# A change to a kernel

A Trainium2 kernel in raw Bass. Each change is traced through the code before it is run; then its result is given, and at the end why.

## The inputs

From the reference program:

~~~python
kernel_name = 'mk_flamingo_gated_d2_seqx_r4_f7f0a2'
~~~

The reference program's inputs, by name, type and shape:

~~~text
x: float32 [8, 256, 256]
ctx_1024: float32 [8, 120, 256]
mask_Bx1x1xS2_ff0: float32 [8, 1, 1, 120]
g_xattn: float32 [2]
g_ffn: float32 [2]
L0_xattn_Wq: float32 [256, 256]
L0_xattn_bq: float32 [256]
L0_xattn_Wk: float32 [256, 256]
L0_xattn_bk: float32 [256]
L0_xattn_Wv: float32 [256, 256]
L0_xattn_bv: float32 [256]
L0_xattn_Wo: float32 [256, 256]
L0_xattn_bo: float32 [256]
L0_ffn_router_w: float32 [256, 8]
L0_ffn_w_gate: float32 [8, 256, 688]
L0_ffn_w_up: float32 [8, 256, 688]
L0_ffn_w_down: float32 [8, 688, 256]
L1_xattn_Wq: float32 [256, 256]
L1_xattn_bq: float32 [256]
L1_xattn_Wk: float32 [256, 256]
L1_xattn_bk: float32 [256]
L1_xattn_Wv: float32 [256, 256]
L1_xattn_bv: float32 [256]
L1_xattn_Wo: float32 [256, 256]
L1_xattn_bo: float32 [256]
L1_ffn_router_w: float32 [8, 256]
L1_ffn_w1_all: float32 [8, 256, 256]
L1_ffn_w2_all: float32 [8, 256, 256]
~~~

## The kernel

This version passes the check below. Parts that the changes do not touch are left out, as marked.

~~~python
from contextlib import ExitStack
import concourse.bass as bass
from concourse import mybir
F32 = mybir.dt.float32
BF16 = mybir.dt.bfloat16
I32 = mybir.dt.int32
U32 = mybir.dt.uint32
ALU = mybir.AluOpType
ACT = mybir.ActivationFunctionType
X = mybir.AxisListType.X
P = 128
NEG = -1000000000.0
def need(eng, sem, value):
    if not isinstance(value, int) or value > 0:
        eng.wait_ge(sem, value)
def apart(eng, passed, *waits):
    for sem, v in waits:
        need(eng, sem, v)
    if any(not isinstance(v, int) for _, v in waits):
        eng.sem_inc(passed, 1)
def flamingo_kernel(nc, x, ctx_rows, mask, g_xattn, g_ffn, attn_w, attn_b, router_w, experts, out):
    NB, S, D = x.shape
    K = ctx_rows.shape[1]
    H = 16
    DH = D // H
    HP = P // DH
    KT = D // P
    NT = NB * S // P
    QT = S // P
    NE = router_w[0].shape[1]
    TOPK = 2
    CH = 4 * K
    HID = [experts[0][0].shape[2], experts[1][0].shape[2]]
    KD = [-(-h // P) for h in HID]
    MAX_BLOCKS = (NT * P * TOPK + NE * (P - 1)) // P
    REGION = NT * P + P
    UPW = [2 * HID[0], HID[1]]
    EW = [KT * UPW[l] + KD[l] * D for l in range(2)]
    U3 = 3
    assert MAX_BLOCKS % U3 == 0 and QT == 2 and KT == 2
    xs_dram = nc.dram_tensor("xs_dram", [NE * REGION, D], F32, kind="Internal").ap()
    ys_dram = nc.dram_tensor("ys_dram", [MAX_BLOCKS * P, D], F32, kind="Internal").ap()
    es = ExitStack()
    with es:
        def sb(name, shape, dt=F32):
            return es.enter_context(nc.sbuf_tensor(name, shape, dt))
        def sem(name):
            return es.enter_context(nc.semaphore(name))
        x_sb = sb("x_sb", [P, NT, D])
        w_all = sb("w_all", [P, NE * EW[0]])
# ... lines 51 to 62 left out
        kT = sb("kT", [P, KT, K])
# ... lines 64 to 76 left out
        share = sb("share", [P, 3968])
        s_sb = share[:, 0:2 * HP * K].rearrange("p (h n) -> p h n", h=2)
        kbd = share[:, 2 * HP * K:4 * HP * K].rearrange("p (m h k) -> p m h k", m=2, h=HP)
        xg = share[:, 0:768].rearrange("p (u d) -> p u d", u=U3)
        xgT = share[:, 768:1024].rearrange("p (k n) -> p k n", k=KT)
        act_sb = share[:, 1024:1712]
# ... lines 83 to 89 stand in the diff
        mask_hi = share[:, NB * K:NB * K + NB * K // 2].bitcast(BF16).rearrange("p (b k) -> p b k", b=NB)
        spare = (NE - 1) * EW[0] + 2 * H * K
        xn2T = w_all[:, spare:spare + D].rearrange("p (k n) -> p k n", k=KT)
        assert 2 * H * K + D <= EW[0]
        mx = sb("mx", [P, 2, HP])
        st1 = sb("st1", [P, QT, 6])
        mv1 = sb("mv1", [P, QT, 2])
        ve1 = sb("ve1", [P, QT])
        rstd1 = sb("rstd1", [P, QT])
        st2 = sb("st2", [P, QT, 6])
# ... lines 100 to 105 stand in the diff
        rk = share[:, 3888:3904].rearrange("p (t e) -> p t e", t=2)
        prod = share[:, 3904:3936].rearrange("p (t k e) -> p t k e", t=2, k=TOPK)
        idxf = share[:, 3936:3940].rearrange("p (t k) -> p t k", t=2)
        top8 = sb("top8", [P, NT, 8])
        onehot = sb("onehot", [P, NT, TOPK, NE])
        maskb = sb("maskb", [P, 2, NE], BF16)
        cumb = sb("cumb", [P, NE], BF16)
        slotf = sb("slotf", [P, NT, TOPK])
        slot_now = sb("slot_now", [P, 2, TOPK], I32)
        cnt = sb("cnt", [P, NE])
        pad_i = sb("pad_i", [P, NE], I32)
        cmpb = pT[:, :, :].rearrange("p a b -> p (a b)")[:, 0:MAX_BLOCKS * NE]
# ... lines 118 to 130 stand in the diff
        ident = sb("ident", [P, P])
        hmask = sb("hmask", [P, HP])
        tri = sb("tri", [P, P], BF16)
# ... lines 134 to 140 stand in the diff
        mhalf = sb("mhalf", [P, QT])
        ps = es.enter_context(nc.psum_tensor("ps", [P, 8, 512], F32))
        L_x = [sem(f"x_loaded{i}") for i in range(4)]
# ... lines 144 to 146 left out
        L_exp = sem("experts_loaded")
        L_xg = [sem(f"block_loaded{u}") for u in range(U3)]
        D_y = [sem(f"block_stored{u}") for u in range(U3)]
        D_sc = sem("tokens_scattered")
        D_pad = sem("pads_scattered")
        D_ga = sem("results_gathered")
        D_out = [sem(f"out_stored{i}") for i in range(2)]
        C_g = sem("consts_pool")
        C_v = sem("consts_vector")
        C_a = sem("gates_ready")
        p_k, p_xnT, p_q, p_v, p_ctx = (sem(n) for n in ("k_psum", "xn1T_psum", "q_psum", "v_psum", "ctxT_psum"))
        p_s, p_t, p_pv, p_o = (sem(n) for n in ("scores_psum", "probsT_psum", "ctx_chunk_psum", "o_psum"))
        p_x2, p_lg, p_rk = (sem(n) for n in ("xn2T_psum", "logits_psum", "rank_psum"))
        a_k, a_xnT, a_q, a_ctx = (sem(n) for n in ("k_sb_ready", "xn1T_ready", "q_ready", "ctxT_ready"))
        a_t, a_exp, a_rt, a_x2, a_lg = (sem(n) for n in ("probsT_ready", "exp_ready", "rinvT_ready", "xn2T_ready", "logits_ready"))
        d_v, d_max, d_sub, d_c = (sem(n) for n in ("v_ready", "max_ready", "shifted_ready", "cT_ready"))
# ... lines 163 to 167 left out
        d_f = sem("final_route_step")
# ... lines 169 to 171 left out
        d_comb, d_c1, d_yn = (sem(n) for n in ("combined", "combine_step", "gather_index_ready"))
        g_kbd, g_ve2, g_rs2, g_ve1, g_rs1, g_vp = (sem(n) for n in (
            "kbd_ready", "vareps2", "rstd2_ready", "vareps1", "rstd1_ready", "vpad_ready"))
        f_cnt = sem("count_psum")
        f_exp = sem("top_exp_ready")
        b_x, b_up, b_h, b_hT, b_y = (sem(n) for n in ("blkT_psum", "up_psum", "h_used", "hT_psum", "y_psum"))
# ... lines 178 to 183 stand in the diff
        def run_steps(eng, l, step):
            step(-1, False, True, True, False)
            step(0, True, True, True, False)
            step(1, True, True, True, True)
            with eng.Fori(2, NB - 2) as b:
                step(b, True, True, True, True)
            step(NB - 2, True, True, False, True)
            step(NB - 1, True, False, False, True)
            step(NB, False, False, False, True)
        def run_blocks(eng, l, step):
            for j in range(U3 + 1):
                step(j, j % U3, (j - 1) // U3, j == 0, False)
            with eng.Fori(1, (MAX_BLOCKS - U3) // U3) as i:
                for u in range(U3):
                    step(U3 * i + (1 + u), (1 + u) % U3, i, False, False)
            for j in (MAX_BLOCKS - 2, MAX_BLOCKS - 1):
# ... lines 200 to 205 stand in the diff
            def load_ctx(l, b):
                sp.dma_start(ctx_sb[0:K, :], ctx_rows[b % NB if isinstance(b, int) else b, :, :]).then_inc(L_ctx, 16)
            def load_att(l):
                for i in (1, 0, 2, 3):
                    sp.dma_start(w_att[:, i, :, :], attn_w[l][i].rearrange("(k p) n -> p k n", p=P)).then_inc(L_w, 16)
            sp.dma_start(x_sb[:, 0:2, :], xv[:, 0:2, :]).then_inc(L_x[0], 16)
            sp.dma_start(ctx_sb[0:K, :], ctx_rows[0, :, :]).then_inc(L_ctx, 16)
            load_att(0)
            for l in range(2):
                q_b, k_b, v_b, o_b = attn_b[l]
                sp.dma_start(bq[:, l, :], q_b).then_inc(L_small, 16)
                sp.dma_start(bk[:, l, :], k_b).then_inc(L_small, 16)
                sp.dma_start(bv[:, l, :], v_b.unsqueeze(0).to_broadcast([P, D])).then_inc(L_small, 16)
                sp.dma_start(bo[:, l, :], o_b.unsqueeze(0).to_broadcast([P, D])).then_inc(L_small, 16)
                sp.dma_start(wr[:, l, :, :], router_w[l].rearrange("(k p) n -> p k n", p=P)).then_inc(L_small, 16)
            sp.dma_start(mask_bc, mask.unsqueeze(0).to_broadcast([P, NB, K])).then_inc(L_small, 16)
            sp.dma_start(gates[:, 0:2], g_xattn.unsqueeze(0).to_broadcast([P, 2])).then_inc(L_small, 16)
            sp.dma_start(gates[:, 2:4], g_ffn.unsqueeze(0).to_broadcast([P, 2])).then_inc(L_small, 16)
# ... lines 224 to 229 stand in the diff
                sp.wait_ge(p_ctx, NB * (l + 1))
                if l == 0:
# ... lines 232 to 237 stand in the diff
                def load_block(j, u):
                    J = MAX_BLOCKS * l + j
                    if not (isinstance(j, int) and j < U3):
# ... lines 241 to 258 stand in the diff
                sp.dma_start(ov[:, b, :, :], x_sb[:, 2 * b:2 * b + 2, :]).then_inc(D_out[b % 2], 16)
            sp.wait_ge(D_out[0], 16 * NB // 2)
            sp.wait_ge(D_out[1], 16 * NB // 2)
        @block.gpsimd
        def _(g):
            g.memset(ident[:], 0.0).then_inc(C_g, 1)
            g.memset(hmask[:], 1.0).then_inc(C_g, 1)
# ... lines 266 to 272 left out
            g.affine_select(out=hmask[:], in_=hmask[:], compare_op=ALU.is_ge, fill=0.0, base=0,
                            pattern=[[-DH, HP]], channel_multiplier=1).then_inc(C_g, 1)
            g.wait_ge(C_g, 8)
            g.affine_select(out=hmask[:], in_=hmask[:], compare_op=ALU.is_ge, fill=0.0, base=DH - 1,
                            pattern=[[DH, HP]], channel_multiplier=-1).then_inc(C_g, 1)
            g.affine_select(out=tri[:], in_=tri[:], compare_op=ALU.is_ge, fill=0.0, base=-1,
                            pattern=[[1, P]], channel_multiplier=-1).then_inc(C_g, 1)
            g.affine_select(out=lower[:], in_=lower[:], compare_op=ALU.is_ge, fill=0.0, base=-1,
                            pattern=[[1, NE], [-1, NE]], channel_multiplier=0).then_inc(C_g, 1)
            def ramp(t, n, step, base, per):
                return g.iota(t, pattern=[[step, n]], base=base, channel_multiplier=per,
# ... lines 284 to 290 stand in the diff
            def rstd(mv, ve, out_, ready, s_ve, v_ve, s_out):
                g.tensor_scalar(ve, mv, 1e-5, None, ALU.add).then_inc(s_ve, 1)
                g.wait_ge(s_ve, v_ve)
                g.tensor_tensor(out_, ve, ready, ALU.pow).then_inc(s_out, 1)
            for l in range(2):
                def ln1_rstd(B):
                    apart(g, g_passed, (d_mv1, 2 * B + 2))
                    rstd(mv1[:, :, 1], ve1[:], rstd1[:], mhalf[:], g_ve1, B + 1, g_rs1)
                def add_bias(B, b):
                    g.wait_ge(d_xn1, B + 1)
                    xb = x_sb[:, bass.ds(2 * b, 2), :]
                    g.tensor_tensor(xb, xb, bo[:, l, :].unsqueeze(1).to_broadcast([P, QT, D]), ALU.add).then_inc(g_bias, 1)
                def gather(B):
                    apart(g, g_passed, (d_yn, B + 1))
                    for t in range(2):
                        for k in range(TOPK):
                            g.indirect_dma_start(yg[:, 0, t, k, :], None, ys_dram,
                                                 bass.IndirectOffsetOnAxis(ap=ynow[:, t, k:k + 1], axis=0)
                                                 ).then_inc(D_ga, 16)
                def ln2_rstd(U, qt):
                    apart(g, g_passed, (d_mv2, U + 1))
                    rstd(mv2[:, qt, 1:2], ve2[:, qt:qt + 1], rstd2[:, qt:qt + 1], mhalf[:, 0:1], g_ve2, U + 1, g_rs2)
                if l == 1:
# ... lines 314 to 336 stand in the diff
                            for k in range(TOPK):
                                g.indirect_dma_start(xs_dram, bass.IndirectOffsetOnAxis(ap=slot_now[:, t, k:k + 1], axis=0),
                                                     kept[:, t, :], None).then_inc(D_sc, 16)
                    if nxt:
                        apart(g, g_passed, (d_v, B + 2), (p_pv, 8 * B + 8 if cur else 0))
                        for s in range(2):
                            i = g.tensor_copy(v_pad[0:K, s::2, s * DH:(s + 1) * DH],
                                              v_tmp[0:K, :].rearrange("p (g s d) -> p s g d", s=2, d=DH)[:, s, :, :])
                        i.then_inc(g_vp, 1)
                    if nn:
                        add_bias(B + 2, b + 2)
# ... lines 348 to 391 stand in the diff
                    if not (isinstance(B, int) and B == 0):
                        a.wait_ge(p_v, B)
                    a.copy(ctxT[:, :, :], ps[:, 7, 0:KT * K].rearrange("p (k n) -> p k n", k=KT)).then_inc(a_ctx, 1)
                def t_evac(U, c):
                    a.wait_ge(p_t, 4 * U + c + 1)
                    need(a, p_pv, 4 * U + c - 1)
                    a.copy(pT[0:K, c % 2, :], ps[0:K, 4 + c % 2, :]).then_inc(a_t, 1)
                def exp(U, qt, h):
                    a.wait_ge(d_sub, 2 * U + h + 1)
                    need(a, p_t, 4 * U - 4)
                    a.activation(p_buf[:, qt, h * HP * K:(h + 1) * HP * K], s_sb[:, h, :], ACT.Exp).then_inc(a_exp, 1)
# ... lines 403 to 410 left out
                def spread(U, qt):
                    a.wait_ge(d_ri, 2 * U + 2)
                    need(a, p_rt, U)
                    a.copy(rinv16[:, :, :], rinv[:, qt, :].unsqueeze(2).to_broadcast([P, H, DH])).then_inc(a_re, 1)
# ... lines 415 to 418 left out
                ctx_evac(NB * l)
                def step(b, cur, nxt, nn, prev):
                    B = NB * l + b
                    U = 2 * B
                    if cur:
                        t_evac(U, 0)
                        t_evac(U, 1)
                    if nxt:
                        a.wait_ge(p_k, B + 2)
                        need(a, g_kbd, B + 1)
# ... lines 429 to 434 stand in the diff
                    if nxt:
                        a.wait_ge(p_xnT, B + 2)
                        need(a, p_q, B + 1)
                        a.copy(xn1T[:, :, :], ps[:, 7, :].rearrange("p (k n) -> p k n", k=KT)).then_inc(a_xnT, 1)
                    if cur:
                        t_evac(U, 3)
                        exp(U + 1, 1, 1)
                    if nxt:
                        a.wait_ge(p_q, B + 2)
                        need(a, p_s, 4 * B + 4)
# ... lines 445 to 448 left out
                    if cur:
                        rt_evac(U)
                    if prev:
                        x2_evac(U - 1)
                        lg_evac(U - 1, B - 1, 1)
                    if nxt:
                        exp(U + 2, 0, 0)
                    if cur:
                        t_evac(U + 1, 0)
# ... lines 458 to 464 stand in the diff
                    if nxt:
                        exp(U + 2, 0, 1)
                    if cur:
# ... lines 468 to 470 left out
                    if nxt:
                        exp(U + 3, 1, 0)
                run_steps(a, l, step)
# ... lines 474 to 480 stand in the diff
                    J = MAX_BLOCKS * l + j
                    nq = len(UP[l]) // 2 or 1
# ... lines 483 to 487 left out
                    else:
                        a.wait_ge(b_up, 4 * MAX_BLOCKS + j + 1)
                        a.wait_ge(e_h, 2 * MAX_BLOCKS + j)
                        a.activation(act_sb[:, 0:HID[1]], ps[:, 0, 0:HID[1]], ACT.Relu).then_inc(e_act, 1)
                    a.wait_ge(b_hT, 2 * j + 1 if l == 0 else 2 * MAX_BLOCKS + j + 1)
                    need(a, b_y, J)
# ... lines 494 to 502 stand in the diff
            v.wait_ge(L_small, 16 * NSMALL)
            v.tensor_scalar(mask_bc, mask_bc, NEG, None, ALU.mult).then_inc(C_v, 1)
            v.memset(mask3[:], 0.0).then_inc(C_v, 1)
            v.wait_ge(C_a, 2)
            for l in range(2):
                v.tensor_scalar(bo[:, l, :], bo[:, l, :], tg[:, l:l + 1], None, ALU.mult).then_inc(C_v, 1)
# ... lines 509 to 516 left out
            for l in range(2):
                F = 22 * l
                def ln1_stats(B, b, loaded=None):
                    if loaded is not None:
                        v.wait_ge(loaded, 16)
                    for t in range(2):
                        v.bn_stats(st1[:, t, :], x_sb[:, 2 * b + t, :] if isinstance(b, int) else
                                   x_sb[:, bass.ds(2 * b + t, 1), :]).then_inc(d_st1, 1)
                    for t in range(2):
                        apart(v, d_passed, (d_st1, 2 * B + t + 1))
                        v.bn_aggr(mv1[:, t, :], st1[:, t, :]).then_inc(d_mv1, 1)
                def ln1_apply(B, b):
                    v.wait_ge(g_rs1, B + 1)
                    v.wait_ge(d_mv1, 2 * B + 2)
                    need(v, p_xnT, B)
                    for t in range(2):
# ... lines 533 to 539 stand in the diff
                            if k:
# ... lines 541 to 547 stand in the diff
                    v.tensor_copy(ynow[:, :, :], yslot[:, bass.ds(2 * b, 2), :]).then_inc(d_yn, 1)
                def shift(U, h):
                    v.wait_ge(p_s, 2 * U + h + 1)
                    sps = ps[:, 2 * h:2 * h + 2, 0:CH].rearrange("p c (h k) -> p c h k", h=4)
                    s4 = s_sb[:, h, :].rearrange("p (c h k) -> p c h k", c=2, h=4)
                    m4 = mx[:, h, :].rearrange("p (c h) -> p c h", c=2)
                    need(v, a_exp, 2 * U + h - 1)
                    v.tensor_reduce(m4, sps, X, ALU.max).then_inc(d_max, 1)
                    v.wait_ge(d_max, 2 * U + h + 1)
                    v.tensor_tensor(s4, sps, m4.unsqueeze(3).to_broadcast([P, 2, 4, K]),
                                    ALU.subtract).then_inc(d_sub, 1)
                def totals(U, qt, h):
                    v.wait_ge(a_exp, 2 * U + h + 1)
                    hs = slice(h * HP, (h + 1) * HP)
                    v.tensor_reduce(rsum[:, qt, hs], p_buf[:, qt, h * HP * K:(h + 1) * HP * K]
                                    .rearrange("p (h k) -> p h k", h=HP), X, ALU.add).then_inc(d_sum, 1)
# ... lines 564 to 566 left out
                def divide(U):
# ... lines 568 to 570 left out
                    v.tensor_tensor(cT[:, :, :], ps[:, 6, 0:KT * P].rearrange("p (k q) -> p k q", k=KT), rT[:, :, :],
                                    ALU.mult).then_inc(d_c, 1)
                def residual(U, T, B, qt):
                    v.wait_ge(p_o, U + 1)
                    v.wait_ge(g_bias, B + 1)
                    xt = x_sb[:, bass.ds(T, 1), :]
                    v.scalar_tensor_tensor(out=xt, in0=ps[:, 7, 0:D].unsqueeze(1), scalar=tg[:, l:l + 1], in1=xt,
                                           op0=ALU.mult, op1=ALU.add).then_inc(d_o, 1)
                    apart(v, d_passed, (d_o, U + 1))
                    v.bn_stats(st2[:, qt, :], xt).then_inc(d_st2, 1)
# ... lines 581 to 586 left out
                def ln2_apply(U, T, B, qt):
# ... lines 588 to 592 left out
                    v.tensor_scalar(xn2[:, qt:qt + 1, :], x_sb[:, bass.ds(T, 1), :], mv2[:, qt, 0:1], rstd2[:, qt:qt + 1],
                                    ALU.subtract, ALU.mult).then_inc(d_xn2, 1)
                def route1(B, b):
# ... lines 596 to 601 left out
                    v.tensor_copy(top8[:, bass.ds(2 * b, 2), :], topnow[:, :, :]).then_inc(d_r1, 1)
                    v.wait_ge(d_r1, 7 * B + 5)
                    v.tensor_copy(idxf[:, :, :], idx8[:, :, 0:TOPK]).then_inc(d_r1, 1)
                    v.wait_ge(d_r1, 7 * B + 6)
                    oh = onehot[:, bass.ds(2 * b, 2), :, :]
                    v.tensor_tensor(oh, iota8[:, :].unsqueeze(1).unsqueeze(1).to_broadcast([P, 2, TOPK, NE]),
                                    idxf[:, :, :].unsqueeze(3).to_broadcast([P, 2, TOPK, NE]), ALU.is_equal).then_inc(d_r1, 1)
# ... lines 609 to 611 left out
                    v.tensor_tensor(maskb[:, :, :], oh[:, :, 0, :], oh[:, :, 1, :], ALU.add).then_inc(d_mask, 1)
                def route2(B, b):
                    v.wait_ge(p_rk, B + 1)
                    v.tensor_tensor(rk[:, :, :], ps[:, 7, 0:2 * NE].rearrange("p (t e) -> p t e", t=2),
                                    eR[:, :].unsqueeze(1).to_broadcast([P, 2, NE]), ALU.add).then_inc(d_rk, 1)
                    v.wait_ge(d_rk, B + 1)
                    v.tensor_tensor(prod[:, :, :, :], onehot[:, bass.ds(2 * b, 2), :, :],
                                    rk[:, :, :].unsqueeze(2).to_broadcast([P, 2, TOPK, NE]), ALU.mult).then_inc(d_r2, 1)
                    v.tensor_tensor(cumb[:, :], cumb[:, :], maskb[:, 0, :], ALU.add).then_inc(d_cum, 1)
                    v.wait_ge(d_r2, 2 * B + 1)
                    v.tensor_reduce(slotf[:, bass.ds(2 * b, 2), :], prod[:, :, :, :], X, ALU.add).then_inc(d_r2, 1)
                    v.wait_ge(d_cum, 2 * B + 1)
                    v.tensor_tensor(cumb[:, :], cumb[:, :], maskb[:, 1, :], ALU.add).then_inc(d_cum, 1)
                    apart(v, d_passed, (d_r2, 2 * B + 2), (D_sc, 64 * B))
                    v.tensor_copy(slot_now[:, :, :], slotf[:, bass.ds(2 * b, 2), :]).then_inc(d_slot, 1)
                def value_bias(B):
                    v.wait_ge(p_v, B + 1)
                    need(v, g_vp, B)
                    v.tensor_tensor(v_tmp[0:K, :], ps[0:K, 7, 0:D], bv[0:K, l, :], ALU.add).then_inc(d_v, 1)
                if l == 1:
                    next_index(0, 0)
                    combine(0, 0)
                    v.wait_ge(d_comb, 2)
                ln1_stats(NB * l, 0, L_x[0] if l == 0 else None)
                ln1_apply(NB * l, 0)
                def step(b, cur, nxt, nn, prev):
                    B = NB * l + b
                    U = 2 * B
                    if nn and l == 1:
                        next_index(b + 2, b + 2)
                    if cur:
                        totals(U + 1, 1, 0)
                        totals(U + 1, 1, 1)
                    if prev:
# ... lines 646 to 653 stand in the diff
                    if cur:
                        residual(U, 2 * b, B, 0)
                    if nxt:
                        shift(U + 2, 1)
                    if cur:
                        ln2_apply(U, 2 * b, B, 0)
                    if nn:
                        if l == 1:
                            combine(b + 2, b + 2)
                            apart(v, d_passed, (d_comb, 2 * (b + 2) + 2))
                        if l == 0 and not cur:
                            v.wait_ge(L_x[1], 16)
                        if l == 0 and cur and not prev:
                            v.wait_ge(L_x[2], 16)
                            v.wait_ge(L_x[3], 16)
                        ln1_stats(B + 2, b + 2)
                    if prev:
                        route2(B - 1, b - 1)
                    if nn:
                        ln1_apply(B + 2, b + 2)
# ... lines 674 to 682 stand in the diff
                        shift(U + 3, 1)
                    if cur:
                        ln2_apply(U + 1, 2 * b + 1, B, 1)
                run_steps(v, l, step)
                bc = lambda t, n: t.unsqueeze(1).to_broadcast([P, n, NE])
                v.wait_ge(d_r1, 7 * NB * (l + 1))
                v.tensor_copy(zsum[:, :], top8[:, :, 0]).then_inc(d_tm, 1)
# ... lines 690 to 696 stand in the diff
                v.wait_ge(d_f, F + 3)
                v.tensor_reduce(nb[:, :], c16, X, ALU.add).then_inc(d_f, 1)
                v.wait_ge(d_f, F + 4)
                c8 = cmpb[:, 0:NE * NE].rearrange("p (e f) -> p e f", e=NE)
                v.tensor_tensor(c8, lower[:, :, :], bc(nb[:, :], NE), ALU.mult).then_inc(d_f, 1)
                v.wait_ge(d_f, F + 5)
                v.tensor_reduce(sbk[:, :], c8, X, ALU.add).then_inc(d_f, 1)
                v.wait_ge(d_f, F + 6)
                v.tensor_scalar(tot1[:, :], nb[:, NE - 1:NE], sbk[:, NE - 1:NE], -1.0, ALU.add, ALU.add).then_inc(d_f, 1)
                v.wait_ge(d_f, F + 7)
                v.tensor_scalar(jc[:, :], jrow[:, :], tot1[:, 0:1], None, ALU.min).then_inc(d_f, 1)
                v.wait_ge(d_f, F + 8)
# ... lines 709 to 711 left out
                v.wait_ge(d_f, F + 9)
                v.tensor_reduce(be[:, :], cj, X, ALU.add).then_inc(d_f, 1)
                v.wait_ge(d_f, F + 10)
                v.tensor_tensor(cj, cj, bc(sbk[:, :], MAX_BLOCKS), ALU.mult).then_inc(d_f, 1)
                v.wait_ge(d_f, F + 11)
                v.tensor_reduce(sbx[:, :], cj, X, ALU.max).then_inc(d_f, 1)
                v.wait_ge(d_f, F + 12)
                v.tensor_tensor(jc[:, :], jc[:, :], sbx[:, :], ALU.subtract).then_inc(d_f, 1)
                v.wait_ge(d_f, F + 13)
                v.tensor_scalar(jc[:, :], jc[:, :], float(P), -float(REGION), ALU.mult, ALU.add).then_inc(d_f, 1)
                v.wait_ge(d_f, F + 14)
                v.scalar_tensor_tensor(out=xrow_i[:, :], in0=be[:, :], scalar=float(REGION), in1=jc[:, :],
                                       op0=ALU.mult, op1=ALU.add).then_inc(d_f, 1)
                v.tensor_scalar(woff_i[:, :], be[:, :], float(EW[l]), -float(EW[l]), ALU.mult, ALU.add).then_inc(d_f, 1)
                v.wait_ge(d_tm, l + 1)
                v.tensor_tensor(top8[:, :, :], top8[:, :, :], zsum[:, :].unsqueeze(2).to_broadcast([P, NT, 8]),
                                ALU.subtract).then_inc(d_f, 1)
                v.scalar_tensor_tensor(out=yoff[:, :], in0=sbk[:, :], scalar=float(P), in1=eR[:, :],
                                       op0=ALU.mult, op1=ALU.subtract).then_inc(d_f, 1)
                v.wait_ge(d_f, F + 18)
                c32 = cmpb[:, 0:NT * TOPK * NE].rearrange("p (n e) -> p n e", e=NE)
                v.tensor_tensor(c32, onehot[:, :, :, :].rearrange("p t k e -> p (t k) e"), bc(yoff[:, :], NT * TOPK),
                                ALU.mult).then_inc(d_f, 1)
                v.wait_ge(d_f, F + 19)
                v.tensor_reduce(yslot[:, :, :].rearrange("p t k -> p (t k)"), c32, X, ALU.add).then_inc(d_f, 1)
# ... lines 737 to 742 stand in the diff
                        x_evac(J, j)
                    if l == 0:
                        for q in range(2):
# ... lines 746 to 748 left out
                            v.tensor_tensor(h_sb[:, 344 * q:344 * q + 344], act_sb[:, 344 * q:344 * q + 344],
                                            ps[:, 2 * q + 1, 0:344], ALU.mult).then_inc(e_h, 1)
                    else:
                        v.wait_ge(e_act, 2 * MAX_BLOCKS + j + 1)
                        v.wait_ge(b_hT, 2 * MAX_BLOCKS + j)
                        v.tensor_tensor(h_sb[:, 0:HID[1]], act_sb[:, 0:HID[1]], act_sb[:, 0:HID[1]], ALU.mult).then_inc(e_h, 1)
# ... lines 755 to 766 left out
                def x_evac(J, j):
                    v.wait_ge(b_x, J + 1)
                    need(v, b_up, 4 * j if l == 0 else 4 * MAX_BLOCKS + j)
                    v.tensor_copy(xgT[:, :, :], ps[:, 7, 0:KT * P].rearrange("p (k n) -> p k n", k=KT)).then_inc(e_x, 1)
                def y_evac(J, u, i):
                    v.wait_ge(b_y, J + 1)
                    need(v, D_y[u], 16 * i + 16 * (MAX_BLOCKS // U3) * l)
                    v.tensor_copy(y_sb[:, u, :], ps[:, 6, 0:D]).then_inc(e_y, 1)
                v.wait_ge(f_exp, l + 1)
                e01 = top8[:, :, 0:TOPK]
                v.tensor_reduce(zsum[:, :], top8[:, :, :], X, ALU.add).then_inc(C_v, 1)
                v.tensor_tensor(wcomb[:, :, 0], top8[:, :, 0], top8[:, :, 1], ALU.add).then_inc(C_v, 1)
                v.wait_ge(C_v, 5 + 6 * l + 2)
                v.scalar_tensor_tensor(out=zsum[:, :], in0=zsum[:, :], scalar=1e-6 if l == 0 else 0.0, in1=wcomb[:, :, 0],
                                       op0=ALU.mult, op1=ALU.add).then_inc(C_v, 1)
                v.wait_ge(C_v, 5 + 6 * l + 3)
                v.reciprocal(zsum[:, :], zsum[:, :]).then_inc(C_v, 1)
                v.wait_ge(C_v, 5 + 6 * l + 4)
                v.tensor_scalar(zsum[:, :], zsum[:, :], tg[:, 2 + l:3 + l], None, ALU.mult).then_inc(C_v, 1)
                v.wait_ge(C_v, 5 + 6 * l + 5)
# ... lines 787 to 796 stand in the diff
            for l in range(2):
                def ctx_t(B):
                    t.wait_ge(L_ctx, 16 * (B + 1))
                    for k in range(KT):
                        i = t.transpose(ps[:, 7, k * K:(k + 1) * K], ctx_sb[0:K, k * P:(k + 1) * P], ident[0:K, 0:K])
                    i.then_inc(p_ctx, 1)
                def k_proj(B):
                    t.wait_ge(a_ctx, B + 1)
                    need(t, d_o, 2 * B - 2)
                    for m in range(KT):
                        for k in range(KT):
                            i = t.matmul(ps[:, 7, m * K:(m + 1) * K], w_att[:, 1, k, m * P:(m + 1) * P], ctxT[:, k, :],
                                         start=(k == 0), stop=(k == KT - 1))
                    i.then_inc(p_k, 1)
                def x_t(B):
                    t.wait_ge(d_xn1, B + 1)
                    t.wait_ge(a_k, B + 1)
# ... lines 814 to 824 left out
                def v_proj(B):
                    for k in range(KT):
                        i = t.matmul(ps[0:K, 7, 0:D], ctxT[:, k, :], w_att[:, 2, k, :], start=(k == 0), stop=(k == KT - 1))
                    i.then_inc(p_v, 1)
                def score(b, U, qt, c):
# ... lines 830 to 837 left out
                    if c % 2 == 1:
                        i.then_inc(p_s, 1)
# ... lines 840 to 888 left out
                if l == 1:
                    t.wait_ge(e_x, MAX_BLOCKS)
                    t.wait_ge(e_y, MAX_BLOCKS)
                t.wait_ge(L_w, 64 * (l + 1))
                t.wait_ge(d_m, 9)
                ctx_t(NB * l)
                def step(b, cur, nxt, nn, prev):
                    B = NB * l + b
                    U = 2 * B
                    if cur:
                        probs_t(U, 0, 0)
                        probs_t(U, 0, 1)
# ... lines 901 to 906 stand in the diff
                    if nxt:
                        x_t(B + 1)
                    if cur:
                        probs_t(U, 0, 3)
                        values(U, B, 2)
                    if nxt:
                        q_proj(B + 1)
                    if cur:
                        values(U, B, 3)
                        rinv_t(U)
                    if nxt:
                        t.wait_ge(a_q, B + 2)
                    if prev:
                        x2_t(U - 1, 1)
                    if nxt:
                        t.wait_ge(g_kbd, B + 2)
                        score(b + 1, U + 2, 0, 0)
                    if prev:
                        route(U - 1)
                    if nxt:
# ... lines 927 to 934 stand in the diff
                    if cur:
                        out_proj(U)
                        probs_t(U + 1, 1, 0)
                        probs_t(U + 1, 1, 1)
# ... lines 939 to 945 stand in the diff
                        probs_t(U + 1, 1, 3)
                        values(U + 1, B, 2)
                    if nn:
                        t.wait_ge(a_ctx, B + 3)
                    if prev:
                        ranks(B - 1)
                    if cur:
                        values(U + 1, B, 3)
                        rinv_t(U + 1)
                    if nxt:
# ... lines 956 to 971 left out
                t.wait_ge(d_cum, 2 * NB * (l + 1))
                t.wait_ge(d_rk, NB * (l + 1))
                t.matmul(ps[:, 7, 0:NE], ones[:, :], cumb[:, :], start=True, stop=True).then_inc(f_cnt, 1)
                t.wait_ge(d_f, 16 + 22 * l)
                t.wait_ge(L_exp, 16 * (4 * NE if l == 0 else 4 * NE + 2 * NE))
                def block_t(j, u, i):
                    J = MAX_BLOCKS * l + j
                    t.wait_ge(L_xg[u], 16 * i + (16 + 16 * (MAX_BLOCKS // U3) * l))
# ... lines 980 to 983 left out
                def up(j):
                    J = MAX_BLOCKS * l + j
                    off = t.value_load(woff_i[0:1, bass.ds(j, 1)], min_val=0, max_val=(NE - 1) * EW[l])
                    t.wait_ge(e_x, J + 1)
# ... lines 988 to 1009 left out
                def down(j):
                    J = MAX_BLOCKS * l + j
                    off = t.value_load(woff_i[0:1, bass.ds(j, 1)], min_val=0, max_val=(NE - 1) * EW[l])
                    t.wait_ge(e_hT, J + 1)
# ... lines 1014 to 1019 left out
                    i.then_inc(b_y, 1)
# ... lines 1021 to 1031 left out
def kernel(**inputs):
# ... lines 1033 to 1037 left out
    def dram(name, a):
        a = np.ascontiguousarray(a)
        arrays[name] = a
        return nc.dram_tensor(name, a.shape, mybir.dt.from_np(a.dtype), kind="ExternalInput").ap()
    I = {k: np.asarray(v) for k, v in inputs.items()}
    attn_w, attn_b, router_w, experts = [], [], [], []
# ... lines 1044 to 1049 left out
    experts = [[dram("gate0", I["L0_ffn_w_gate"]), dram("up0", I["L0_ffn_w_up"]), dram("down0", I["L0_ffn_w_down"])],
# ... lines 1051 to 1059 left out
~~~

## The check

Each version is built for the chip and then run in the instruction-level simulator with its race detector on. The run must end, and the outputs must be finite and agree with the reference within bounds. A version can fail by a data race, a semaphore race, a deadlock, NaN or inf, wrong values, a read of memory that it has not written, or a refusal by the build. The simulator fills memory that was never written with NaN and refuses most reads of bytes that still belong to an earlier tile. The race detector takes semaphore waits and drains, with what follows from them, as order. Queue order serves between TensorE's matmuls and transposes, except in the row-tile case below; on another engine it does not order a compute instruction's write after an earlier compute instruction's read, whatever the distance. It also counts as data races, when nothing orders them, two engines on one PSUM bank and 32-partition quadrant, reads included; two matmuls from different row tiles of one tiling mode into one bank and quadrant; and two Pool instructions in which different Q7 cores both read or both write the same 16 partitions, the cores being counted from each operand's start partition. A wait on an engine's compute instruction covers its earlier compute instructions. Most reads of SBUF or PSUM bytes last written under another tensor's name are refused, padding included.

## Change 1, to the kernel above

~~~diff
--- before.py
+++ after.py
@@ -83,7 +83,7 @@
         h_sb = share[:, 1712:2400]
         hT = share[:, 2400:3168].rearrange("p (c n) -> p c n", c=6)
         y_sb = share[:, 3168:3936].rearrange("p (u d) -> p u d", u=U3)
-        zrow = y_sb[:, U3 - 1, :]
+        zrow = y_sb[:, 1, :]
         p_buf = w_all[:, (NE - 1) * EW[0]:(NE - 1) * EW[0] + 2 * H * K].rearrange("p (q n) -> p q n", q=2)
         yg = w_all[:, NE * EW[1]:NE * EW[1] + NB * QT * TOPK * D].rearrange("p (b t k d) -> p b t k d", b=NB, t=QT, k=TOPK)
         mask_bc = share[:, 0:NB * K].rearrange("p (b k) -> p b k", b=NB)
@@ -100,6 +100,7 @@
         mv2 = sb("mv2", [P, QT, 2])
         ve2 = sb("ve2", [P, QT])
         rstd2 = sb("rstd2", [P, QT])
+        jc, be, sbx = (share[:, 2048 + n * MAX_BLOCKS:2048 + (n + 1) * MAX_BLOCKS] for n in range(3))
         logits = share[:, 3840:3856].rearrange("p (t e) -> p t e", t=2)
         topnow = share[:, 3856:3872].rearrange("p (t e) -> p t e", t=2)
         idx8 = share[:, 3872:3888].bitcast(U32).rearrange("p (t e) -> p t e", t=2)
@@ -118,13 +119,11 @@
         nb = sb("nb", [P, NE])
         sbk = sb("sbk", [P, NE])
         tot1 = sb("tot1", [P, 1])
-        jc = sb("jc", [P, MAX_BLOCKS])
-        be = sb("be", [P, MAX_BLOCKS])
-        sbx = sb("sbx", [P, MAX_BLOCKS])
         xrow_i = sb("xrow_i", [P, MAX_BLOCKS], I32)
         woff_i = sb("woff_i", [P, MAX_BLOCKS], I32)
         yoff = sb("yoff", [P, NE])
         yslot = sb("yslot", [P, NT, TOPK])
+        yslot_i = sb("yslot_i", [P, NT, TOPK], I32)
         ynow = sb("ynow", [P, 2, TOPK], I32)
         zsum = sb("zsum", [P, NT])
         wcomb = sb("wcomb", [P, NT, TOPK])
@@ -134,7 +133,6 @@
         ones = sb("ones", [P, P], BF16)
         iota8 = sb("iota8", [P, NE])
         eR = sb("eR", [P, NE])
-        padbase = sb("padbase", [P, NE])
         thr = sb("thr", [P, NT])
         jrow = sb("jrow", [P, MAX_BLOCKS])
         lower = sb("lower", [P, NE, NE])
@@ -178,6 +176,7 @@
         e_x, e_act, e_hT, e_hTv, e_y, e_h = (sem(n) for n in ("blkT_ready", "act_ready", "hT_ready_a", "hT_ready_v", "y_ready", "h_ready"))
         g_z = sem("zeros_ready")
         g_bias = sem("bias_added")
+        d_yi = sem("last_indices_ready")
         g_passed, d_passed = sem("pool_passed"), sem("vector_passed")
         block = es.enter_context(nc.Block())
         NSMALL = 2 * 5 + 3
@@ -200,6 +199,20 @@
                 step(j, j % U3, (j - 1) // U3, False, j == MAX_BLOCKS - 1)
         UP = [[(0, 0, 344), (1, HID[0], 344), (2, 344, 344), (3, HID[0] + 344, 344)], [(0, 0, HID[1])]]
         DOWN = [[(c, min(P, HID[l] - c * P)) for c in range(KD[l])] for l in range(2)]
+        def load_experts(eng, l, es_):
+            base = [w_all[:, e * EW[l]:(e + 1) * EW[l]] for e in range(NE)]
+            for e in es_:
+                ups, down = experts[l][:-1], experts[l][-1]
+                for i, w in enumerate(ups):
+                    dst = base[e][:, 0:KT * UPW[l]].rearrange("p (k n) -> p k n", k=KT)
+                    eng.dma_start(dst[:, :, i * HID[l]:(i + 1) * HID[l]],
+                                w[e, :, :].rearrange("(k p) n -> p k n", p=P)).then_inc(L_exp, 16)
+                full = HID[l] // P
+                dst = base[e][:, KT * UPW[l]:].rearrange("p (c n) -> p c n", c=KD[l])
+                eng.dma_start(dst[:, 0:full, :],
+                            down[e, 0:full * P, :].rearrange("(c p) n -> p c n", p=P)).then_inc(L_exp, 16)
+                if HID[l] % P:
+                    eng.dma_start(dst[0:HID[l] % P, full, :], down[e, full * P:, :]).then_inc(L_exp, 16)
         @block.sync
         def _(sp):
             xv = x.rearrange("b (t p) d -> p (b t) d", p=P)
@@ -224,6 +237,9 @@
             for i, (a, z) in enumerate(((2, 4), (4, 8), (8, 16))):
                 sp.dma_start(x_sb[:, a:z, :], xv[:, a:z, :]).then_inc(L_x[i + 1], 16)
             for l in range(2):
+                if l == 1:
+                    sp.wait_ge(b_y, MAX_BLOCKS)
+                    load_experts(sp, 1, range(NE))
                 with sp.Fori(1, NB) as b:
                     sp.wait_ge(p_ctx, NB * l + b)
                     sp.dma_start(ctx_sb[0:K, :], ctx_rows[bass.ds(b, 1), :, :].rearrange("b k d -> (b k) d")).then_inc(L_ctx, 16)
@@ -232,6 +248,11 @@
                     sp.dma_start(ctx_sb[0:K, :], ctx_rows[0, :, :]).then_inc(L_ctx, 16)
                     sp.wait_ge(p_o, NT)
                     load_att(1)
+                sp.wait_ge(d_f, 2 + 22 * l)
+                sp.wait_ge(g_z, l + 1)
+                for e in range(NE):
+                    row = sp.value_load(pad_i[0:1, e:e + 1], min_val=0, max_val=NE * REGION - P)
+                    sp.dma_start(xs_dram[bass.ds(row, P), :], zrow).then_inc(D_pad, 16)
                 sp.wait_ge(D_sc, 16 * TOPK * NT * (l + 1))
                 sp.wait_ge(D_pad, 16 * NE * (l + 1))
                 sp.wait_ge(d_f, 16 + 22 * l)
@@ -241,18 +262,11 @@
                         sp.wait_ge(b_x, J - U3 + 1)
                     row = sp.value_load(xrow_i[0:1, bass.ds(j, 1)], min_val=0, max_val=NE * REGION - P)
                     sp.dma_start(xg[:, u, :], xs_dram[bass.ds(row, P), :]).then_inc(L_xg[u], 16)
-                def store_block(j, u):
-                    J = MAX_BLOCKS * l + j
-                    sp.wait_ge(e_y, J + 1)
-                    sp.dma_start(ys_dram[bass.ds(j * P, P), :], y_sb[:, u, :]).then_inc(D_y[u], 16)
                 for j in range(U3):
                     load_block(j, j)
                 with sp.Fori(1, MAX_BLOCKS // U3) as i:
                     for u in range(U3):
                         load_block(U3 * i + u, u)
-                        store_block(U3 * i + (u - U3), u)
-                for j in range(MAX_BLOCKS - U3, MAX_BLOCKS):
-                    store_block(j, j % U3)
             ov = out.rearrange("b (t p) d -> p b t d", p=P)
             for b in range(NB):
                 sp.wait_ge(d_comb, NT + 2 * (b + 1))
@@ -284,7 +298,6 @@
                               allow_small_or_imprecise_dtypes=True)
             ramp(iota8[:], NE, 1, 0, 0)
             ramp(eR[:], NE, REGION, 0, 0)
-            ramp(padbase[:], NE, REGION, 0, 1)
             ramp(thr[:], NT, P, 0, 0).then_inc(C_g, 1)
             ramp(jrow[:], MAX_BLOCKS, 1, 0, 0).then_inc(C_g, 1)
             g.memset(v_pad[:], 0.0).then_inc(C_g, 1)
@@ -314,23 +327,29 @@
                     for u in range(U3):
                         g.wait_ge(D_y[u], 16 * MAX_BLOCKS // U3)
                     gather(0)
+                def keys(B, cur):
+                    g.wait_ge(a_k, B + 1)
+                    if cur:
+                        g.wait_ge(p_s, 4 * B)
+                    g.tensor_tensor(kbd, kT[:, :, :].unsqueeze(2).to_broadcast([P, KT, HP, K]),
+                                    hmask[:, :].unsqueeze(1).unsqueeze(3).to_broadcast([P, KT, HP, K]),
+                                    ALU.mult).then_inc(g_kbd, 1)
+                keys(NB * l, False)
                 ln1_rstd(NB * l)
                 add_bias(NB * l, 0)
                 def step(b, cur, nxt, nn, prev):
                     B = NB * l + b
-                    if nxt:
-                        g.wait_ge(a_k, B + 2)
-                        if cur:
-                            g.wait_ge(p_s, 4 * B + 4)
-                        g.tensor_tensor(kbd, kT[:, :, :].unsqueeze(2).to_broadcast([P, KT, HP, K]),
-                                        hmask[:, :].unsqueeze(1).unsqueeze(3).to_broadcast([P, KT, HP, K]),
-                                        ALU.mult).then_inc(g_kbd, 1)
+                    if nxt and cur:
+                        keys(B + 1, cur)
                     if nn and l == 1:
                         gather(b + 2)
                     if cur:
                         ln2_rstd(2 * B, 0)
                     if nn:
                         ln1_rstd(B + 2)
+                    if prev and not cur:
+                        g.wait_ge(p_s, 4 * NB * (l + 1))
+                        g.memset(zrow, 0.0).then_inc(g_z, 1)
                     if prev:
                         apart(g, g_passed, (d_keep, B), (d_slot, B))
                         for t in range(2):
@@ -348,44 +367,30 @@
                     if cur:
                         ln2_rstd(2 * B + 1, 1)
                 run_steps(g, l, step)
-                g.wait_ge(d_f, 2 + 22 * l)
-                g.memset(zrow, 0.0).then_inc(g_z, 1)
-                g.wait_ge(g_z, l + 1)
-                for e in range(NE):
-                    g.indirect_dma_start(xs_dram, bass.IndirectOffsetOnAxis(ap=pad_i[:, e:e + 1], axis=0),
-                                         zrow, None).then_inc(D_pad, 16)
+                def store(j, u):
+                    g.wait_ge(e_y, MAX_BLOCKS * l + j + 1)
+                    g.dma_start(ys_dram[bass.ds(j * P, P), :], y_sb[:, u, :]).then_inc(D_y[u], 16)
+                with g.Fori(0, MAX_BLOCKS // U3) as i:
+                    for u in range(U3):
+                        store(U3 * i + u, u)
             for u in range(U3):
                 g.wait_ge(D_y[u], 2 * 16 * MAX_BLOCKS // U3)
-            with g.Fori(0, NB) as b:
-                apart(g, g_passed, (d_yn, b + (NB + 1)))
+            g.wait_ge(d_yi, 1)
+            for b in range(NB):
                 for t in range(2):
                     for k in range(TOPK):
-                        g.indirect_dma_start(yg[:, 0, t, k, :], None, ys_dram,
-                                             bass.IndirectOffsetOnAxis(ap=ynow[:, t, k:k + 1], axis=0)
+                        g.indirect_dma_start(yg[:, b, t, k, :], None, ys_dram,
+                                             bass.IndirectOffsetOnAxis(ap=yslot_i[:, 2 * b + t, k:k + 1], axis=0)
                                              ).then_inc(D_ga, 16)
         @block.scalar
         def _(a):
-            def load_experts(l, es_):
-                base = [w_all[:, e * EW[l]:(e + 1) * EW[l]] for e in range(NE)]
-                for e in es_:
-                    ups, down = experts[l][:-1], experts[l][-1]
-                    for i, w in enumerate(ups):
-                        dst = base[e][:, 0:KT * UPW[l]].rearrange("p (k n) -> p k n", k=KT)
-                        a.dma_start(dst[:, :, i * HID[l]:(i + 1) * HID[l]],
-                                    w[e, :, :].rearrange("(k p) n -> p k n", p=P)).then_inc(L_exp, 16)
-                    full = HID[l] // P
-                    dst = base[e][:, KT * UPW[l]:].rearrange("p (c n) -> p c n", c=KD[l])
-                    a.dma_start(dst[:, 0:full, :],
-                                down[e, 0:full * P, :].rearrange("(c p) n -> p c n", p=P)).then_inc(L_exp, 16)
-                    if HID[l] % P:
-                        a.dma_start(dst[0:HID[l] % P, full, :], down[e, full * P:, :]).then_inc(L_exp, 16)
             a.wait_ge(L_small, 16 * NSMALL)
             a.activation(tg[:, :], gates[:, :], ACT.Tanh).then_inc(C_a, 1)
             a.mul(bq4[:, :, :], bq[:, :, :], 0.25).then_inc(C_a, 1)
             a.wait_ge(C_a, 2)
             a.wait_ge(L_w, 64)
             a.wait_ge(L_x[0], 16)
-            load_experts(0, range(NE - 1))
+            load_experts(a, 0, range(NE - 1))
             for l in range(2):
                 def ctx_evac(B):
                     a.wait_ge(p_ctx, B + 1)
@@ -429,6 +434,8 @@
                         for m in range(KT):
                             i = a.activation(kT[:, m, :], ps[:, 7, m * K:(m + 1) * K], ACT.Identity, bias=bk[:, l, m:m + 1])
                         i.then_inc(a_k, 1)
+                    if nn and not cur:
+                        ctx_evac(B + 2)
                     if cur:
                         t_evac(U, 2)
                         spread(U, 0)
@@ -458,7 +465,7 @@
                         t_evac(U + 1, 1)
                         spread(U + 1, 1)
                         t_evac(U + 1, 2)
-                    if nn:
+                    if nn and cur:
                         ctx_evac(B + 2)
                     if cur:
                         t_evac(U + 1, 3)
@@ -474,7 +481,7 @@
                 if l == 0:
                     a.wait_ge(p_t, 4 * NT)
                     a.wait_ge(p_lg, NT)
-                    load_experts(0, [NE - 1])
+                    load_experts(a, 0, [NE - 1])
                 a.wait_ge(d_f, 17 + 22 * l)
                 a.activation(top8[:, :, :], top8[:, :, :], ACT.Exp).then_inc(f_exp, 1)
                 def blk(j, u, i, first, last):
@@ -494,9 +501,6 @@
                     n = min(4, KD[l])
                     a.copy(hT[:, 0:n, :], ps[:, 4, 0:n * P].rearrange("p (c n) -> p c n", c=n)).then_inc(e_hT, 1)
                 run_blocks(a, l, blk)
-                if l == 0:
-                    a.wait_ge(b_y, MAX_BLOCKS)
-                    load_experts(1, range(NE))
         @block.vector
         def _(v):
             v.memset(cumb[:], 0.0).then_inc(C_v, 1)
@@ -533,7 +537,7 @@
                         i = v.tensor_scalar(xn1[:, t:t + 1, :], x_sb[:, bass.ds(2 * b + t, 1), :], mv1[:, t, 0:1],
                                             rstd1[:, t:t + 1], ALU.subtract, ALU.mult)
                     i.then_inc(d_xn1, 1)
-                def combine(B, b):
+                def combine(B, b, gb=0):
                     v.wait_ge(D_ga, 64 * (B + 1))
                     for k in range(TOPK):
                         for t in range(2):
@@ -541,7 +545,7 @@
                                 v.wait_ge(d_c1, 2 * B + t + 1)
                             xt = x_sb[:, bass.ds(2 * b + t, 1), :]
                             v.scalar_tensor_tensor(
-                                out=xt, in0=yg[:, 0, t, k:k + 1, :], scalar=wcomb[:, bass.ds(2 * b + t, 1), k:k + 1].rearrange("p a b -> p (a b)"),
+                                out=xt, in0=yg[:, gb, t, k:k + 1, :], scalar=wcomb[:, bass.ds(2 * b + t, 1), k:k + 1].rearrange("p a b -> p (a b)"),
                                 in1=xt, op0=ALU.mult, op1=ALU.add).then_inc(d_comb if k else d_c1, 1)
                 def next_index(B, b):
                     apart(v, d_passed, (D_ga, 64 * B))
@@ -646,8 +650,11 @@
                         keep(B - 1)
                     if cur:
                         divide(U)
+                    if nxt and not cur:
+                        value_bias(B + 1)
                     if nxt:
                         shift(U + 2, 0)
+                    if nxt and cur:
                         value_bias(B + 1)
                     if prev:
                         route1(B - 1, b - 1)
@@ -674,9 +681,9 @@
                     if cur:
                         divide(U + 1)
                     if nxt:
+                        shift(U + 3, 0)
                         totals(U + 2, 0, 0)
                         totals(U + 2, 0, 1)
-                        shift(U + 3, 0)
                     if cur:
                         residual(U + 1, 2 * b + 1, B, 1)
                     if nxt:
@@ -690,7 +697,7 @@
                 v.wait_ge(f_cnt, l + 1)
                 v.tensor_copy(cnt[:, :], ps[:, 7, 0:NE]).then_inc(d_f, 1)
                 v.wait_ge(d_f, F + 1)
-                v.tensor_tensor(pad_i[:, :], cnt[:, :], padbase[:, :], ALU.add).then_inc(d_f, 1)
+                v.tensor_tensor(pad_i[:, :], cnt[:, :], eR[:, :], ALU.add).then_inc(d_f, 1)
                 c16 = cmpb[:, 0:NE * NT].rearrange("p (e t) -> p e t", e=NE)
                 v.tensor_tensor(c16, cnt[:, :].unsqueeze(2).to_broadcast([P, NE, NT]),
                                 thr[:, :].unsqueeze(1).to_broadcast([P, NE, NT]), ALU.is_gt).then_inc(d_f, 1)
@@ -737,6 +744,9 @@
                 v.wait_ge(d_f, F + 20)
                 v.tensor_tensor(yslot[:, :, :], yslot[:, :, :], slotf[:, :, :], ALU.add).then_inc(d_f, 1)
                 v.memset(cumb[:], 0.0).then_inc(d_f, 1)
+                if l == 1:
+                    v.wait_ge(d_f, F + 21)
+                    v.tensor_copy(yslot_i[:, :, :], yslot[:, :, :]).then_inc(d_yi, 1)
                 def blk(j, u, i, first, last):
                     J = MAX_BLOCKS * l + j
                     if first:
@@ -787,10 +797,8 @@
                 v.tensor_tensor(wcomb[:, :, :], e01, zsum[:, :].unsqueeze(2).to_broadcast([P, NT, TOPK]), ALU.mult).then_inc(C_v, 1)
                 v.wait_ge(C_v, 5 + 6 * l + 6)
                 run_blocks(v, l, blk)
-            with v.Fori(0, NB) as b:
-                apart(v, d_passed, (D_ga, 64 * b + 64 * NB))
-                v.tensor_copy(ynow[:, :, :], yslot[:, bass.ds(2 * b, 2), :]).then_inc(d_yn, 1)
-                combine(b + NB, b)
+            for b in range(NB):
+                combine(b + NB, b, b)
         @block.tensor
         def _(t):
             t.wait_ge(C_g, 14)
@@ -901,6 +909,12 @@
                         values(U, B, 0)
                     if nxt:
                         k_proj(B + 1)
+                    if nxt and not cur:
+                        t.wait_ge(a_k, B + 2)
+                        v_proj(B + 1)
+                        t.wait_ge(d_v, B + 2)
+                        ctx_t(B + 2)
+                        t.wait_ge(a_ctx, B + 3)
                     if cur:
                         probs_t(U, 0, 2)
                         values(U, B, 1)
@@ -927,8 +941,9 @@
                         score(b + 1, U + 2, 0, 1)
                     if prev:
                         t.wait_ge(a_lg, U)
-                    if nxt:
+                    if nxt and cur:
                         v_proj(B + 1)
+                    if nxt:
                         score(b + 1, U + 2, 0, 2)
                         score(b + 1, U + 2, 0, 3)
                         t.wait_ge(d_v, B + 2)
@@ -939,7 +954,7 @@
                         values(U + 1, B, 0)
                         probs_t(U + 1, 1, 2)
                         t.wait_ge(d_o, U + 1)
-                    if nn:
+                    if nn and cur:
                         ctx_t(B + 2)
                     if cur:
                         values(U + 1, B, 1)
~~~

### Trace

1. Hunks in order.
- `zrow` moves to `y_sb[:, 1, :]` (share 3424:3680).
- `jc, be, sbx` move into share from 2048.
- `yslot_i` is added and `padbase` removed. Semaphore `d_yi` is added.
- `load_experts` takes an engine. The layer-1 load moves to sync.
- The pad writes move to sync as plain DMAs.
- The block stores move to Pool.
- The first `keys` moves before the steps. The `zrow` memset moves into step NB.
- The final gathers become 32 unrolled DMAs into `yg[:, b]`.
- Scalar, Vector and TensorE change their first-step order (`ctx_evac`, `value_bias`, `v_proj`, `ctx_t`).
- `shift(U + 3, 0)` precedes the totals.
- `pad_i` adds `eR`.
- The final combine is unrolled with `gb`.

2. Sizes. D=256, NB=8, NT=16 and NE=8, so MAX_BLOCKS = (4096+1016)//128 = 39. HID[0] is 688, so EW[0] = 2·1376 + 6·256 = 4288. REGION is 2176.

3. Does `zrow` hit live data? Layer 0 has no earlier use of slot 1 as `y_sb`, and for the `kbd` bytes there Pool's memset waits `p_s` at 4·NB·(l+1), which covers the last scores. For layer 1, Pool waited for `D_y[u]` at 16·13 before its steps, so the old stores have landed. Sync reads it after `g_z` reaches l+1. `y_evac` overwrites it only after `b_y`, which follows `L_xg`, which follows sync's wait on `D_pad`. Closed.

4. Are the pad rows the same? Before, partition p wrote row cnt + REGION·e + p. Now the start is cnt + REGION·e and 128 rows follow, which are the same rows. The largest start is 7·2176+2048 = 17280, and the bound NE·REGION−P is also 17280. Scatter rows are ranks below cnt, hence disjoint from the pads even while the last scatters fly. `pad_i` is I32 and is the second `d_f` increment, which sync's wait at 2+22l covers. The removed `padbase` ramp carried no increment, so `C_g` still reaches 14.

5. `jc`, `be` and `sbx` at 2048:2165 overlap `h_sb` (1712:2400). Their last readers are `xrow_i` and `woff_i`, increments 15 and 16. Vector waits for F+18 before any h write. For layer 1, `f_cnt` comes from TensorE after its layer-0 reads of h. With K = 120 from the input list, `kbd` (1920:3840) overlaps them too. The last scores precede `f_cnt` on TensorE in any case, and the next `kbd` comes after the blocks. Closed.

6. Does the first step deadlock? Take l=0, B=-1. TensorE runs `k_proj(0)`, and Scalar raises `a_k` to 1. Pool's `keys(0)` needs only that, and `k_proj` comes before `x_t`, so nothing on the way to `a_k` 1 waits on Pool's rstd. TensorE then runs `v_proj(0)`, and Vector runs `value_bias(0)` before `shift`, raising `d_v` to 1. `ctx_t(1)` needs L_ctx 32, which sync issues after p_ctx ≥ 1. `ctx_evac(1)` waits p_ctx 2 and p_v 1, both reachable, and raises a_ctx to 2. Bank 7 passes along a_k, d_v and a_ctx. For l=1 the `keys(8)` wait a_k 9 follows e_x and e_y of 39, which Pool's stores already allowed. No cycle.

7. `keys(8)` writes over old `h_sb`, `hT` and `y_sb` columns. TensorE's `e_y` wait means Vector finished with them, TensorE itself read `h_sb` and `hT` earlier, and Pool has waited `D_y` for the stores of `y_sb`. Closed.

8. `shift(U+3, 0)` before the totals: it needs a_exp 2(U+3)-1 = 2U+5, which is exactly `exp(U + 2, 0, 0)`. The totals read `p_buf` of the other qt. Closed.

9. The layer-1 expert load on sync waits b_y 39, so all layer-0 weight reads are done. HID[1] ≤ 512 gives EW[1] ≤ 2048, so `yg` ends by 16384+8192 = 24576, below `p_buf` at 30016. TensorE waits for the full `L_exp` total. Closed.

10. Stores on Pool: each waits e_y, and `y_evac` waits on the per-slot `D_y[u]` before reuse, so one store per semaphore is in flight. Closed.

11. `yslot_i` is copied after d_f F+21, which is the `yslot` add, and Pool waits `d_yi` 1. The indices are I32 `[P,1]`. Closed.

12. Final gathers: which increments meet each `D_ga` wait? In layer 1 the gathers bring D_ga to 8·64 = 512, with one group in flight, because `next_index` waits `(D_ga, 64 * B)` before releasing `ynow`. The old tail kept this with `(D_ga, 64 * b + 64 * NB)`. Both that wait and `d_yn` are gone.

13. Now Pool issues 4 gathers for b=0, 4 for b=1, up to 32 in all, each `.then_inc(D_ga, 16)`, with no wait between groups. Vector's `combine(8, 0, 0)` waits `v.wait_ge(D_ga, 64 * (B + 1))` = 576, which is 64 above 512. With 32 DMAs in flight, 512 increments are pending and any 64 satisfy it. Under b=3 the wait is 768, with 256 of 512 pending. Only b=7, waiting 1024, is the full total.

14. Does queue order on Pool help? The Trainium skill's DMA page says that DMAs in flight on one semaphore can meet a threshold through a later DMA's early engine completions, and asks for a semaphore per in-flight slot. It also says that sharing a queue does not order completion. Nothing else orders a gather of b=0 before Vector's read of `yg[:, 0]`. Of the other shared semaphores printed, `L_w`, `L_small`, `L_exp`, `D_pad`, and `D_sc` at its end, are waited at totals, while `L_x` is split per load. The suspicion stands.

15. The separate `yg[:, b]` slots remove the write-after-read hazard, but not the ambiguous partial waits.

16. Weighing: the reordered first steps, pad rows and overlays close. The partial waits on `D_ga` with eight groups in flight can be met by different increments on every schedule. A read of `yg` before it lands is the consequence, but the semaphore race is the fault at the wait itself. The forecast is a semaphore race, the remaining doubt being whether the detector treats one Pool queue's completions as ordered.

Verdict before the run: it fails with a semaphore race (chance of passing: 14 in 100).

### Result

The version failed with a semaphore race.

~~~text
SemaphoreRace: DVE (I-4467) waits for semaphore $116 results_gathered >= 576, which can be met by Pool (I-1230) (incremented it to 528), Pool (I-1233) (incremented it to 544), Pool (I-1236) (incremented it to 560), Pool (I-1239) (incremented it to 576) and also by Pool (I-1272) (incremented it to 752), Pool (I-1275) (incremented it to 768), Pool (I-1278) (incremented it to 784), Pool (I-1281) (incremented it to 800): on hardware the wait may pass after either.
~~~

## Trying a fix

Steps 12 to 14 found this: Vector's wait for `results_gathered` at 576 belongs to `combine(8, 0, 0)`; Pool's increments to 528 through 576 are group 0, those to 752 through 800 a later group. Each final group needs its own semaphore, keeping the eight in flight together.

~~~diff
--- before.py
+++ after.py
@@ -149,4 +149,5 @@
         D_pad = sem("pads_scattered")
         D_ga = sem("results_gathered")
+        D_gf = [sem(f"last_gathered{b}") for b in range(NB)]
         D_out = [sem(f"out_stored{i}") for i in range(2)]
         C_g = sem("consts_pool")
@@ -382,5 +383,5 @@
                         g.indirect_dma_start(yg[:, b, t, k, :], None, ys_dram,
                                              bass.IndirectOffsetOnAxis(ap=yslot_i[:, 2 * b + t, k:k + 1], axis=0)
-                                             ).then_inc(D_ga, 16)
+                                             ).then_inc(D_gf[b], 16)
         @block.scalar
         def _(a):
@@ -538,6 +539,9 @@
                                             rstd1[:, t:t + 1], ALU.subtract, ALU.mult)
                     i.then_inc(d_xn1, 1)
-                def combine(B, b, gb=0):
-                    v.wait_ge(D_ga, 64 * (B + 1))
+                def combine(B, b, gb=0, landed=None):
+                    if landed is None:
+                        v.wait_ge(D_ga, 64 * (B + 1))
+                    else:
+                        v.wait_ge(landed, 64)
                     for k in range(TOPK):
                         for t in range(2):
@@ -799,5 +803,5 @@
                 run_blocks(v, l, blk)
             for b in range(NB):
-                combine(b + NB, b, b)
+                combine(b + NB, b, b, D_gf[b])
         @block.tensor
         def _(t):
~~~

Each final group has exactly four gathers, so its semaphore can reach 64 only when all four have landed, and no other group can raise it. `D_ga` keeps the 512 of layer 1, one group in flight. The eight added semaphores should fit the 256 on the core, of which some are reserved, though some declarations are left out. The larger doubt is a second fault in the reordered first steps or the overlays, hidden by the first; the trace's closures on them hold when recounted. Chance of passing: 83 in 100.

The patched version passed the check.

The run confirms that the patch clears the reported race and shows no second fault; the patched version was not run on a chip. It cures the fault: the eight groups may still fly together, and no overlap or part of the change is given up. The first cause calls the increments "to 752 through 800 a later group"; they belong to two, two gathers of b=3 and two of b=4. No other printed place needs mending.

## Why change 1 failed

Vector's wait at 576 counts the increments of group 0, but increments of later groups can meet it too. It is a race because those are ordered neither after the wait nor after the increments that it counts; an increment ordered after either would be safe. In the starting kernel the removed `apart(v, d_passed, (D_ga, 64 * b + 64 * NB))` and Pool's wait on `d_yn` kept one group in flight.

A chip would be exposed: the Trainium skill's page on DMA bandwidth and descriptors says that later DMAs' early engine completions can fill a shared count, and reports stale reads on trn2. This kernel's case on a chip is not run.

The trace in hindsight. The forecast was right, and by the real cause. Steps 12 and 13 decided it, and both hold.

The doubt left in step 16, whether the detector takes one Pool queue's completions as ordered, is settled by the message for the increments of these gathers at this wait: it does not. Steps 5 and 7 touch overlays whose extent depends on K, which is 120 by the input list; step 5 rests on the order of use. The trace named the unlanded read of `yg` as a consequence; the per-group waits of the patched version remove that too.

To carry over. When a change lets several groups of DMAs fly at once on a semaphore that used to carry one group, check every wait below the final total. It is safe if every increment that it does not count is ordered after the wait or after the increments that it counts. Where neither holds, a semaphore for each group in flight, a wait for the full count, or a wait that restores such an order removes the race.
